# Attended-sum tail work shared between the Vector, GpSimd and Scalar engines

A Trainium2 kernel in raw Bass, reviewed for correctness before it was run.

## The reference

~~~python
import numpy as np
import jax
import jax.numpy as jnp
def _softmax(x, axis=-1):
    return jax.nn.softmax(x, axis=axis)
def _gelu(x):
    return jax.nn.gelu(x, approximate=True)
def _silu(x):
    return jax.nn.silu(x)
def _sigmoid(x):
    return jax.nn.sigmoid(x)
def _layernorm(x, axis=-1, eps=1e-05):
    m = jnp.mean(x, axis=axis, keepdims=True)
    v = jnp.var(x, axis=axis, keepdims=True)
    return (x - m) / jnp.sqrt(v + eps)
def _scatter_add(tgt, idx, src, axis=0):
    return tgt.at[idx].add(src)
def _segment_sum(src, seg, n):
    return jax.ops.segment_sum(src, seg, n)
kernel_name = 'mk_rec_standalone_d1_rec_r8_1fd4c3'
def setup_inputs(seed: int=0):
    np.random.seed(seed)
    _w = jnp.asarray
    def _rec_inputs():
        import jax
        import jax.numpy as jnp
        _rk = jax.random.key(seed)
        r_candidate_features = -0.000928989 + 1.00043 * jax.random.normal(jax.random.fold_in(_rk, 1), (512, 128), jnp.float32)
        r_history_features = -7.74141e-05 + 0.99993 * jax.random.normal(jax.random.fold_in(_rk, 2), (512, 200, 128), jnp.float32)
        r_history_length = jax.random.randint(jax.random.fold_in(_rk, 3), (512,), 1, 201, jnp.int32)
        return (r_candidate_features, r_history_features, r_history_length)
    r_candidate_features, r_history_features, r_history_length = _rec_inputs()
    def _L0_rec_setup():
        import jax, jax.numpy as jnp
        import numpy as np
        B, S, F, E, A = (1024, 200, 128, 64, 64)
        H1, H2, H3 = (128, 64, 32)
        EPS = 1e-05
        def _bn(x, g, be, m, v):
            return (x - m) * jax.lax.rsqrt(v + EPS) * g + be
        key = jax.random.key(seed)
        ks = jax.random.split(key, 24)
        w = lambda k, shape: jax.random.normal(k, shape, dtype=jnp.float32) * 0.05
        inp = {'candidate_features': jax.random.normal(ks[0], (B, F), dtype=jnp.float32), 'history_features': jax.random.normal(ks[1], (B, S, F), dtype=jnp.float32), 'history_length': jax.random.randint(ks[2], (B,), 1, S + 1, dtype=jnp.int32), 'Wi': w(ks[3], (F, E)), 'bi': jnp.zeros((E,), jnp.float32), 'Wq': w(ks[4], (E, A)), 'Wk': w(ks[5], (E, A)), 'Wv': w(ks[6], (A,)), 'W1': w(ks[7], (3 * E, H1)), 'b1': jnp.zeros((H1,), jnp.float32), 'g1': jnp.ones((H1,), jnp.float32), 'be1': jnp.zeros((H1,), jnp.float32), 'm1': w(ks[8], (H1,)), 'v1': jax.random.uniform(ks[9], (H1,), jnp.float32, 0.5, 1.5), 'W2': w(ks[10], (H1, H2)), 'b2': jnp.zeros((H2,), jnp.float32), 'g2': jnp.ones((H2,), jnp.float32), 'be2': jnp.zeros((H2,), jnp.float32), 'm2': w(ks[11], (H2,)), 'v2': jax.random.uniform(ks[12], (H2,), jnp.float32, 0.5, 1.5), 'W3': w(ks[13], (H2, H3)), 'b3': jnp.zeros((H3,), jnp.float32), 'g3': jnp.ones((H3,), jnp.float32), 'be3': jnp.zeros((H3,), jnp.float32), 'm3': w(ks[14], (H3,)), 'v3': jax.random.uniform(ks[15], (H3,), jnp.float32, 0.5, 1.5), 'Wo': w(ks[16], (H3, 1)), 'bo': jnp.zeros((1,), jnp.float32)}
        return inp
    _L0_rec_all = _L0_rec_setup()
    _L0_rec_in = {k: v for k, v in _L0_rec_all.items() if k in ('Wi', 'bi', 'Wq', 'Wk', 'Wv', 'W1', 'b1', 'g1', 'be1', 'm1', 'v1', 'W2', 'b2', 'g2', 'be2', 'm2', 'v2', 'W3', 'b3', 'g3', 'be3', 'm3', 'v3', 'Wo', 'bo')}
    del _L0_rec_all
    return {'r_candidate_features': r_candidate_features, 'r_history_features': r_history_features, 'r_history_length': r_history_length, 'L0_rec_Wi': _L0_rec_in['Wi'], 'L0_rec_bi': _L0_rec_in['bi'], 'L0_rec_Wq': _L0_rec_in['Wq'], 'L0_rec_Wk': _L0_rec_in['Wk'], 'L0_rec_Wv': _L0_rec_in['Wv'], 'L0_rec_W1': _L0_rec_in['W1'], 'L0_rec_b1': _L0_rec_in['b1'], 'L0_rec_g1': _L0_rec_in['g1'], 'L0_rec_be1': _L0_rec_in['be1'], 'L0_rec_m1': _L0_rec_in['m1'], 'L0_rec_v1': _L0_rec_in['v1'], 'L0_rec_W2': _L0_rec_in['W2'], 'L0_rec_b2': _L0_rec_in['b2'], 'L0_rec_g2': _L0_rec_in['g2'], 'L0_rec_be2': _L0_rec_in['be2'], 'L0_rec_m2': _L0_rec_in['m2'], 'L0_rec_v2': _L0_rec_in['v2'], 'L0_rec_W3': _L0_rec_in['W3'], 'L0_rec_b3': _L0_rec_in['b3'], 'L0_rec_g3': _L0_rec_in['g3'], 'L0_rec_be3': _L0_rec_in['be3'], 'L0_rec_m3': _L0_rec_in['m3'], 'L0_rec_v3': _L0_rec_in['v3'], 'L0_rec_Wo': _L0_rec_in['Wo'], 'L0_rec_bo': _L0_rec_in['bo']}
def reference(r_candidate_features, r_history_features, r_history_length, L0_rec_Wi, L0_rec_bi, L0_rec_Wq, L0_rec_Wk, L0_rec_Wv, L0_rec_W1, L0_rec_b1, L0_rec_g1, L0_rec_be1, L0_rec_m1, L0_rec_v1, L0_rec_W2, L0_rec_b2, L0_rec_g2, L0_rec_be2, L0_rec_m2, L0_rec_v2, L0_rec_W3, L0_rec_b3, L0_rec_g3, L0_rec_be3, L0_rec_m3, L0_rec_v3, L0_rec_Wo, L0_rec_bo):
    import jax
    import jax.numpy as jnp
    def _L0_rec_ref(candidate_features, history_features, history_length, Wi, bi, Wq, Wk, Wv, W1, b1, g1, be1, m1, v1, W2, b2, g2, be2, m2, v2, W3, b3, g3, be3, m3, v3, Wo, bo):
        import jax, jax.numpy as jnp
        import numpy as np
        B, S, F, E, A = (1024, 200, 128, 64, 64)
        H1, H2, H3 = (128, 64, 32)
        EPS = 1e-05
        def _bn(x, g, be, m, v):
            return (x - m) * jax.lax.rsqrt(v + EPS) * g + be
        cand = candidate_features @ Wi + bi
        hist = history_features @ Wi + bi
        qh = cand @ Wq
        kh = hist @ Wk
        hidden = jax.nn.relu(qh[:, None, :] + kh)
        scores = hidden @ Wv
        seq = jnp.arange(hist.shape[1])
        mask = seq[None, :] < history_length[:, None]
        scores = jnp.where(mask, scores, -1000000000.0)
        attn = jax.nn.softmax(scores, axis=1)
        interest = jnp.einsum('bs,bse->be', attn, hist)
        lens = history_length[:, None].astype(hist.dtype)
        avg = jnp.sum(hist * mask[:, :, None], axis=1) / lens
        x = jnp.concatenate([interest, cand, avg], axis=1)
        x = jax.nn.relu(_bn(x @ W1 + b1, g1, be1, m1, v1))
        x = jax.nn.relu(_bn(x @ W2 + b2, g2, be2, m2, v2))
        x = jax.nn.relu(_bn(x @ W3 + b3, g3, be3, m3, v3))
        logits = x @ Wo + bo
        return jax.nn.sigmoid(logits)[:, 0]
    y = _L0_rec_ref(r_candidate_features, r_history_features, r_history_length, L0_rec_Wi, L0_rec_bi, L0_rec_Wq, L0_rec_Wk, L0_rec_Wv, L0_rec_W1, L0_rec_b1, L0_rec_g1, L0_rec_be1, L0_rec_m1, L0_rec_v1, L0_rec_W2, L0_rec_b2, L0_rec_g2, L0_rec_be2, L0_rec_m2, L0_rec_v2, L0_rec_W3, L0_rec_b3, L0_rec_g3, L0_rec_be3, L0_rec_m3, L0_rec_v3, L0_rec_Wo, L0_rec_bo)
    return y
_drawn_inputs = setup_inputs
def setup_inputs(seed=0):
    import zlib
    import numpy as np
    out = dict(_drawn_inputs(seed))
    spreads = {'L0_rec_bi': (0.0, 0.8),
     'L0_rec_b1': (0.0, 2.0),
     'L0_rec_g1': (1.0, 0.6),
     'L0_rec_be1': (0.0, 0.8),
     'L0_rec_b2': (0.0, 2.0),
     'L0_rec_g2': (1.0, 0.6),
     'L0_rec_be2': (0.0, 2.0),
     'L0_rec_b3': (0.0, 2.0),
     'L0_rec_g3': (1.0, 0.6),
     'L0_rec_be3': (0.0, 2.0)}
    factors = {'r_candidate_features': 8.0,
     'r_history_features': 8.0,
     'L0_rec_Wi': 8.0,
     'L0_rec_Wq': 8.0,
     'L0_rec_Wk': 8.0,
     'L0_rec_Wv': 8.0,
     'L0_rec_W1': 8.0,
     'L0_rec_m1': 37.767,
     'L0_rec_v1': 8.0,
     'L0_rec_W2': 8.0,
     'L0_rec_m2': 64.0,
     'L0_rec_v2': 8.0,
     'L0_rec_W3': 8.0,
     'L0_rec_m3': 64.0,
     'L0_rec_v3': 8.0,
     'L0_rec_Wo': 3.724}
    for name, (base, spread) in spreads.items():
        noise = np.random.default_rng([zlib.crc32(name.encode()), seed]).standard_normal(out[name].shape)
        drawn = base * np.exp(spread * noise) if base else spread * noise
        out[name] = jnp.asarray(drawn.astype(out[name].dtype))
    for name, factor in factors.items():
        out[name] = (out[name] * factor).astype(out[name].dtype)
    return out
~~~

## The kernel before

This version passed the check below.

~~~python
from contextlib import ExitStack
import concourse.bass as bass
from concourse import mybir
F32 = mybir.dt.float32
BF16 = mybir.dt.bfloat16
I32 = mybir.dt.int32
ALU = mybir.AluOpType
ACT = mybir.ActivationFunctionType
USERS, SEQ, FEAT, EMB = 512, 200, 128, 64
HID1, HID2, HID3 = 128, 64, 32
BN_EPS = 1e-05
MASKED = -1e30
HALF = USERS // 2
QUADS = HALF // 2
QCOLS = 2 * SEQ
UNITS = QUADS // 2
SB_QUADS = 8
SB_UNITS = SB_QUADS // 2
UNIT_PAIRS = 4
SUPERBLOCKS = QUADS // SB_QUADS
LAST = SUPERBLOCKS - 1
LOAD_SLOTS = 6
KEPT_SLOTS = 20
HID_SLOTS = 2 * SB_QUADS
DELAY = 9
SCORE_AT = SB_UNITS + 1
MAX_AT = SCORE_AT + 1
WARMUPS = 8
MORE_WARMUPS = 6
GAP_WARMUPS = 4
TAIL_WARMUPS = 3
COPIES = 3
TILE_ROWS = 8
FREE_AT = UNITS - DELAY
PART_UNITS = UNITS - 8
MLP_PARTS = (slice(0, UNIT_PAIRS * PART_UNITS), slice(UNIT_PAIRS * PART_UNITS, HALF))
PARAM_COLS = {}
_at = 0
for _name, _width in (("wi", EMB), ("wiT", FEAT), ("wk2", 2 * EMB), ("wq2", 2 * EMB), ("bi", 1), ("wv", 1),
                      ("keep1", 1), ("keep2", 1), ("row", 1), ("w1", 3 * HID1), ("w2", HID2), ("w3", HID3), ("wo", 1),
                      ("bo", 1), ("b", 3), ("g", 3), ("be", 3), ("m", 3), ("v", 3)):
    PARAM_COLS[_name] = (_at, _width)
    _at += _width
PARAMS = _at
EARLY = PARAM_COLS["w1"][0]
def build(nc, hist_dram, cand_dram, params_dram, lens_dram, out_dram):
    with ExitStack() as ctx:
        def sb(name, shape, dt=F32):
            return ctx.enter_context(nc.sbuf_tensor(name, shape, dt))
        def psum(name, shape):
            return ctx.enter_context(nc.psum_tensor(name, shape, F32))
        def sem(name):
            return ctx.enter_context(nc.semaphore(name))
        params = sb("params", [128, PARAMS])
        def param(name, rows=slice(0, 128)):
            at, width = PARAM_COLS[name]
            return params[rows, at:at + width]
        def key_weights(h):
            at = PARAM_COLS["wk2"][0]
            return params[64 * h:64 * h + 64, at:at + EMB]
        history = sb("history", [128, LOAD_SLOTS, 2, 4, SEQ])
        candT = sb("candT", [128, 2, QUADS, 2])
        row_item = sb("row_item", [128, 2 * TILE_ROWS, EMB])
        warmup = sb("warmup", [128, QCOLS], BF16)
        lens_raw = sb("lens_raw", [128, HALF + SUPERBLOCKS], I32)
        lens = sb("lens", [128, HALF + SUPERBLOCKS])
        pair_len = lens[:, 0:HALF]
        row_len = lens[:, HALF:HALF + SUPERBLOCKS]
        folded = sb("folded", [128, EMB])
        wv_rows = sb("wv_rows", [128, 2, 4, 32])
        cand = sb("cand", [128, HALF])
        query_bias = sb("query_bias", [128, 1])
        query = sb("query", [128, HALF])
        item = sb("item", [128, SEQ])
        spread = sb("spread", [128, 2 * TILE_ROWS, EMB], BF16)
        hidden = sb("hidden", [128, HID_SLOTS, 2, SEQ])
        kept = sb("kept", [128, KEPT_SLOTS, 2, SEQ])
        scratch = sb("scratch", [128, 2, 2, SEQ])
        mask_bias = sb("mask_bias", [128, 2, SEQ])
        scores = sb("scores", [128, 2, SEQ])
        neg_max = sb("neg_max", [128, 2])
        weights = sb("weights", [128, 2, SEQ])
        weight_sum = sb("weight_sum", [128, 2])
        inv_sum = sb("inv_sum", [128, 2])
        part_a = sb("part_a", [128, SEQ], BF16)
        part_b = sb("part_b", [128, SEQ], BF16)
        attn = sb("attn", [128, SEQ])
        rest = sb("rest", [128, SEQ])
        parts = sb("parts", [128, 2, SEQ], BF16)
        hist_sum = sb("hist_sum", [128, HALF])
        attended = sb("attended", [128, HALF])
        interest = sb("interest", [128, HALF])
        average = sb("average", [128, HALF])
        inv_len = sb("inv_len", [128, HALF])
        count = sb("count", [128, HALF])
        bn_scale = sb("bn_scale", [128, 3])
        bn_shift = sb("bn_shift", [128, 3])
        bn_power = sb("bn_power", [128, 3])
        x1 = sb("x1", [HID1, 2, HALF])
        x2 = sb("x2", [HID2, 2, HALF])
        x3 = sb("x3", [HID3, 2, HALF])
        table_loader = sb("table_loader", [1, 1])
        result = sb("result", [1, 2, HALF])
        hist_ps = psum("hist_ps", [128, 2, 512])
        key_ps = psum("key_ps", [128, 2, 512])
        score_ps = psum("score_ps", [128, 2, 512])
        attn_ps = psum("attn_ps", [128, 2, 512])
        w1 = param("w1").rearrange("p (c n) -> p c n", c=3)
        z1 = hist_ps[:, :, 0:HALF]
        z2, z3, z4 = (score_ps[0:n, bank, :].rearrange("p (h n) -> p h n", h=2)
                      for n, bank in ((HID2, 0), (HID3, 0), (1, 1)))
        def attn_banks(unit):
            return key_ps if unit >= FREE_AT and unit % 2 == 1 else attn_ps
        def key_banks(unit):
            return hist_ps if unit == UNITS - 1 else key_ps
        warmup_cleared = sem("warmup_cleared")
        early_landed = sem("early_landed")
        late_landed = sem("late_landed")
        cand_landed = sem("cand_landed")
        lens_landed = sem("lens_landed")
        batch_landed = [sem(f"batch_landed{i}") for i in range(LOAD_SLOTS)]
        first_quad_landed = sem("first_quad_landed")
        item_made = sem("item_made")
        row_item_made = sem("row_item_made")
        spread_made = sem("spread_made")
        wv_steps = sem("wv_steps")
        wv_ready = sem("wv_ready")
        lens_ready = sem("lens_ready")
        folded_product = sem("folded_product")
        folded_ready = sem("folded_ready")
        bias_product = sem("bias_product")
        bias_ready = sem("bias_ready")
        query_product = sem("query_product")
        query_ready = sem("query_ready")
        cand_product = sem("cand_product")
        cand_ready = sem("cand_ready")
        hist_ready = sem("hist_ready")
        masked_summed = sem("masked_summed")
        key_ready = sem("key_ready")
        relu_done = sem("relu_done")
        scored = sem("scored")
        mask_ready = sem("mask_ready")
        max_ready = sem("max_ready")
        exp_done = sem("exp_done")
        inv_ready = sem("inv_ready")
        split_steps = sem("split_steps")
        parts_ready = sem("parts_ready")
        attn_spread = sem("attn_spread")
        attn_summed = sem("attn_summed")
        bn_steps = sem("bn_steps")
        bn_ready = sem("bn_ready")
        count_ready = sem("count_ready")
        inv_len_ready = sem("inv_len_ready")
        mean_steps = sem("mean_steps")
        average_ready = sem("average_ready")
        interest_ready = sem("interest_ready")
        z1_ready = sem("z1_ready")
        x1_ready = sem("x1_ready")
        z2_ready = sem("z2_ready")
        x2_ready = sem("x2_ready")
        z3_ready = sem("z3_ready")
        x3_ready = sem("x3_ready")
        z4_ready = sem("z4_ready")
        result_ready = sem("result_ready")
        result_stored = sem("result_stored")
        block = ctx.enter_context(nc.Block())
        def wait(eng, semaphore, value):
            if value > 0:
                eng.wait_ge(semaphore, value)
        @block.sync
        def _(sp):
            def load(unit):
                wait(sp, hist_ready, 2 * (unit - LOAD_SLOTS + 1))
                slot = unit % LOAD_SLOTS
                sp.dma_start(history[:, slot, :, :, :].rearrange("f h p s -> f (h p s)"),
                             hist_dram[unit, :, :]).then_inc(batch_landed[slot], 16)
            hist_quads = hist_dram[0, :, :].rearrange("f (h p s) -> f h p s", h=2, p=4)
            sp.dma_start(history[:, 0, :, 0:2, :], hist_quads[:, :, 0:2, :]).then_inc(first_quad_landed, 16)
            sp.dma_start(history[:, 0, :, 2:4, :], hist_quads[:, :, 2:4, :]).then_inc(batch_landed[0], 16)
            sp.dma_start(candT[:, :, :, :].rearrange("f h g v -> f (h g v)"), cand_dram).then_inc(cand_landed, 16)
            for unit in range(1, UNITS):
                load(unit)
                if unit == LOAD_SLOTS - 1:
                    sp.dma_start(params[:, EARLY:PARAMS], params_dram[:, EARLY:PARAMS]).then_inc(late_landed, 16)
            sp.wait_ge(result_ready, 2)
            sp.dma_start(out_dram.rearrange("(a n) -> a n", a=1), result[:, :, :].rearrange("a h n -> a (h n)")).then_inc(result_stored, 16)
            sp.wait_ge(result_stored, 16)
        @block.gpsimd
        def _(pool):
            pool.iota(item[:, :], pattern=[[1, SEQ]], base=0, channel_multiplier=0,
                      allow_small_or_imprecise_dtypes=True).then_inc(item_made, 1)
            pool.iota(row_item[:, :, :], pattern=[[1, 2 * TILE_ROWS], [0, EMB]], base=0, channel_multiplier=0,
                      allow_small_or_imprecise_dtypes=True).then_inc(row_item_made, 1)
            pool.memset(wv_rows[:, :, :, :], 0.0).then_inc(wv_steps, 1)
            pool.wait_ge(wv_steps, 1)
            for v in range(2):
                wv_view = wv_rows[:, v, :, :].rearrange("p k (c n) -> p k c n", n=TILE_ROWS)
                for j in range(2):
                    rows = wv_view[64 * j:64 * j + 64, :, 0:COPIES, :]
                    pool.affine_select(out=rows, in_=rows, compare_op=ALU.not_equal, fill=1.0, base=j ^ v,
                                       pattern=[[2, 4], [0, COPIES], [-1, TILE_ROWS]],
                                       channel_multiplier=0).then_inc(wv_steps, 1)
            pool.wait_ge(wv_steps, 5)
            pool.wait_ge(early_landed, 16)
            pool.tensor_scalar(wv_rows[:, :, :, :], wv_rows[:, :, :, :], param("wv"), 1.0, ALU.mult, ALU.mult).then_inc(wv_ready, 1)
            pool.wait_ge(row_item_made, 1)
            pool.tensor_scalar(spread[:, :, :], row_item[:, :, :], param("row"), 1.0,
                               ALU.is_equal, ALU.mult).then_inc(spread_made, 1)
            def mask(j):
                wait(pool, max_ready, j - 1)
                pool.tensor_scalar(mask_bias[:, j % 2, :], item[:, :], row_len[:, j:j + 1], MASKED,
                                   ALU.is_ge, ALU.mult).then_inc(mask_ready, 1)
            def split(j):
                bank = j % 2
                done = 4 * j
                pool.wait_ge(inv_ready, j + 1)
                wait(pool, parts_ready, j)
                pool.tensor_scalar(attn[:, :], weights[:, bank, :], inv_sum[:, bank:bank + 1], 1.0,
                                   ALU.mult, ALU.mult).then_inc(split_steps, 1)
                pool.tensor_scalar(part_a[:, :], weights[:, bank, :], inv_sum[:, bank:bank + 1], param("keep1"),
                                   ALU.mult, ALU.mult).then_inc(split_steps, 1)
                pool.wait_ge(split_steps, done + 2)
                pool.tensor_tensor(rest[:, :], attn[:, :], part_a[:, :], ALU.subtract).then_inc(split_steps, 1)
                pool.wait_ge(split_steps, done + 3)
                pool.tensor_scalar(part_b[:, :], rest[:, :], param("keep2"), 1.0,
                                   ALU.mult, ALU.mult).then_inc(split_steps, 1)
                pool.wait_ge(split_steps, done + 4)
                wait(pool, attn_spread, SB_UNITS * (j - 1))
                pool.tensor_tensor(parts[:, bank, :], rest[:, :], part_b[:, :], ALU.subtract).then_inc(parts_ready, 1)
            pool.wait_ge(lens_ready, 1)
            mask(0)
            mask(1)
            pool.tensor_scalar(count[:, :], pair_len, float(SEQ), 0.0, ALU.min, ALU.max).then_inc(count_ready, 1)
            pool.wait_ge(late_landed, 16)
            pool.memset(bn_power[:, :], -0.5).then_inc(bn_steps, 1)
            pool.tensor_scalar(bn_scale[:, :], param("v"), BN_EPS, None, ALU.add).then_inc(bn_steps, 1)
            pool.tensor_tensor(bn_shift[:, :], param("b"), param("m"), ALU.subtract).then_inc(bn_steps, 1)
            pool.wait_ge(bn_steps, 3)
            pool.tensor_tensor(bn_scale[:, :], bn_scale[:, :], bn_power[:, :], ALU.pow).then_inc(bn_steps, 1)
            pool.wait_ge(bn_steps, 4)
            pool.tensor_tensor(bn_scale[:, :], bn_scale[:, :], param("g"), ALU.mult).then_inc(bn_steps, 1)
            pool.wait_ge(bn_steps, 5)
            pool.tensor_tensor(bn_shift[:, :], bn_shift[:, :], bn_scale[:, :], ALU.mult).then_inc(bn_steps, 1)
            pool.wait_ge(bn_steps, 6)
            pool.tensor_tensor(bn_shift[:, :], bn_shift[:, :], param("be"), ALU.add).then_inc(bn_ready, 1)
            for j in range(LAST):
                split(j)
                if j + 2 <= LAST:
                    mask(j + 2)
        @block.scalar
        def _(act):
            def relu(unit):
                act.wait_ge(key_ready, unit + 1)
                wait(act, scored, unit // SB_UNITS - 1)
                banks = key_banks(unit)
                for at in range(2):
                    g = 2 * unit + at
                    for v in range(2):
                        act.activation(hidden[:, g % HID_SLOTS, v, :], banks[:, v, at * SEQ:(at + 1) * SEQ], ACT.Relu,
                                       bias=query[:, 2 * g + v:2 * g + v + 1]).then_inc(relu_done, 1)
            def exponent(j):
                bank = j % 2
                act.wait_ge(max_ready, j + 1)
                wait(act, parts_ready, j - 1)
                act.activation(weights[:, bank, :], scores[:, bank, :], ACT.Exp, bias=neg_max[:, bank:bank + 1], scale=-1.0,
                               accum_out=weight_sum[:, bank:bank + 1]).then_inc(exp_done, 1)
            def mlp_stage(n, stage):
                pairs = MLP_PARTS[n]
                if stage == 1:
                    act.wait_ge(bn_ready, 1)
                    act.wait_ge(z1_ready, n + 1)
                    act.activation(x1[:, :, pairs], z1[:, :, pairs], ACT.Relu, bias=bn_shift[:, 0:1],
                                   scale=bn_scale[:, 0:1]).then_inc(x1_ready, 1)
                if stage == 2:
                    act.wait_ge(z2_ready, n + 1)
                    act.activation(x2[:, :, pairs], z2[:, :, pairs], ACT.Relu, bias=bn_shift[0:HID2, 1:2],
                                   scale=bn_scale[0:HID2, 1:2]).then_inc(x2_ready, 1)
                if stage == 3:
                    act.wait_ge(z3_ready, n + 1)
                    act.activation(x3[:, :, pairs], z3[:, :, pairs], ACT.Relu, bias=bn_shift[0:HID3, 2:3],
                                   scale=bn_scale[0:HID3, 2:3]).then_inc(x3_ready, 1)
                if stage == 4:
                    act.wait_ge(z4_ready, n + 1)
                    act.activation(result[:, :, pairs], z4[:, :, pairs], ACT.Sigmoid,
                                   bias=param("bo", slice(0, 1))).then_inc(result_ready, 1)
            act.dma_start(params[:, 0:EARLY], params_dram[:, 0:EARLY]).then_inc(early_landed, 16)
            act.dma_start(lens_raw[:, :], lens_dram).then_inc(lens_landed, 16)
            act.wait_ge(bias_product, 1)
            act.activation(query_bias[:, :], attn_ps[:, 1, 0:1], ACT.Copy).then_inc(bias_ready, 1)
            act.wait_ge(query_product, 1)
            act.wait_ge(bias_ready, 1)
            act.activation(query[:, :], attn_ps[:, 0, 0:HALF], ACT.Identity, bias=query_bias[:, 0:1]).then_inc(query_ready, 1)
            act.wait_ge(cand_product, 1)
            act.activation(cand[:, :], score_ps[:, 0, 0:HALF], ACT.Identity, bias=param("bi")).then_inc(cand_ready, 1)
            act.wait_ge(query_ready, 1)
            for unit in range(UNITS):
                j, at = divmod(unit + 1 - MAX_AT, SB_UNITS)
                relu(unit)
                if at == 0 and j >= 0:
                    exponent(j)
            exponent(LAST)
            act.activation(table_loader[:, :], param("bo", slice(0, 1)), ACT.Sigmoid)
            for stage in range(1, 4):
                mlp_stage(0, stage)
            mlp_stage(1, 1)
            mlp_stage(1, 2)
            mlp_stage(0, 4)
            mlp_stage(1, 3)
            mlp_stage(1, 4)
        @block.tensor
        def _(pe):
            def keep_busy(bank=1):
                pe.matmul(score_ps[:, bank, 0:QCOLS], warmup[:, 0:128], warmup[:, :], start=True, stop=True)
            def queries():
                for name in ("wk2", "wq2"):
                    product = pe.matmul(attn_ps[:, 1, 0:1], param(name, slice(0, EMB)), param("bi", slice(0, EMB)),
                                        start=(name == "wk2"), stop=(name == "wq2"))
                product.then_inc(bias_product, 1)
                pe.wait_ge(cand_landed, 16)
                pe.wait_ge(folded_ready, 1)
                by_column = attn_ps[:, 0, 0:HALF].rearrange("p (g v) -> p g v", v=2)
                for v in range(2):
                    for j in range(2):
                        product = pe.matmul(by_column[64 * j:64 * j + 64, :, v], folded[:, :], candT[:, j ^ v, :, v],
                                            start=True, stop=True)
                product.then_inc(query_product, 1)
                for h in range(2):
                    product = pe.matmul(score_ps[64 * h:64 * h + 64, 0, 0:HALF], param("wi"),
                                        candT[:, h, :, :].rearrange("f g v -> f (g v)"), start=True, stop=True)
                product.then_inc(cand_product, 1)
            def project(g):
                unit, at = divmod(g, 2)
                slot = unit % LOAD_SLOTS
                if g == 0:
                    pe.wait_ge(first_quad_landed, 16)
                elif at == 0 or g == 1:
                    pe.wait_ge(batch_landed[slot], 16 * (unit // LOAD_SLOTS + 1))
                wait(pe, masked_summed, 2 * (g - 1))
                for h in range(2):
                    product = pe.matmul(hist_ps[64 * h:64 * h + 64, g % 2, 0:QCOLS], param("wi"),
                                        history[:, slot, h, 2 * at:2 * at + 2, :].rearrange("f p s -> f (p s)"),
                                        start=True, stop=True)
                product.then_inc(hist_ready, 1)
            def keys(unit):
                first = 2 * unit % KEPT_SLOTS
                pe.wait_ge(masked_summed, 4 * (unit + 1))
                if unit < UNITS - 1:
                    wait(pe, relu_done, 4 * unit)
                banks = key_banks(unit)
                for j in range(2):
                    for h in range(2):
                        product = pe.matmul(banks[64 * j:64 * j + 64, h ^ j, 0:QCOLS], key_weights(h),
                                            kept[64 * h:64 * h + 64, first:first + 2, h ^ j, :], start=True, stop=True)
                product.then_inc(key_ready, 1)
            def score(j):
                pe.wait_ge(relu_done, 2 * SB_QUADS * (j + 1))
                wait(pe, max_ready, j - 1)
                for k in range(4):
                    for c in range(4):
                        quad = (SB_QUADS * j + 2 * k + c // 2) % HID_SLOTS
                        product = pe.matmul(score_ps[32 * c:32 * c + 32, j % 2, 0:SEQ], wv_rows[:, c % 2, k, :],
                                            hidden[:, quad, c % 2, :], start=(k == 0), stop=(k == 3))
                product.then_inc(scored, 1)
            def spread_attn(unit):
                j, k = divmod(unit, SB_UNITS)
                if k == 0:
                    pe.wait_ge(parts_ready, j + 1)
                if unit == FREE_AT:
                    pe.wait_ge(relu_done, 4 * (UNITS - 1))
                else:
                    wait(pe, attn_summed, UNIT_PAIRS * (unit - 1 if unit > FREE_AT else unit))
                banks = attn_banks(unit)
                for v in range(2):
                    for at in range(2):
                        rows = slice(64 * at, 64 * at + 64)
                        for h in range(2):
                            product = pe.matmul(banks[64 * h:64 * h + 64, at, v * SEQ:(v + 1) * SEQ],
                                                spread[rows, TILE_ROWS * v + 2 * k + h, :], parts[rows, j % 2, :],
                                                start=True, stop=True)
                product.then_inc(attn_spread, 1)
            def mlp_stage(n, stage):
                pairs = MLP_PARTS[n]
                if stage == 0:
                    pe.wait_ge(late_landed, 16)
                    pe.wait_ge(average_ready, n + 1)
                    for c, x in ((1, cand), (2, average)):
                        for h in range(2):
                            rows = slice(64 * h, 64 * h + 64)
                            pe.matmul(z1[:, h, pairs], w1[rows, c, :], x[rows, pairs],
                                      start=(c == 1), stop=False, skip_group_check=True)
                if stage == 1:
                    pe.wait_ge(interest_ready, n + 1)
                    for h in range(2):
                        rows = slice(64 * h, 64 * h + 64)
                        product = pe.matmul(z1[:, h, pairs], w1[rows, 0, :], interest[rows, pairs],
                                            start=False, stop=True, skip_group_check=True)
                    product.then_inc(z1_ready, 1)
                if stage == 2:
                    pe.wait_ge(x1_ready, n + 1)
                    pe.matmul(z2[:, :, pairs], param("w2"), x1[:, :, pairs], start=True, stop=True).then_inc(z2_ready, 1)
                if stage == 3:
                    pe.wait_ge(x2_ready, n + 1)
                    pe.matmul(z3[:, :, pairs], param("w3", slice(0, HID2)), x2[:, :, pairs],
                              start=True, stop=True).then_inc(z3_ready, 1)
                if stage == 4:
                    pe.wait_ge(max_ready, SUPERBLOCKS)
                    pe.wait_ge(x3_ready, n + 1)
                    pe.matmul(z4[:, :, pairs], param("wo", slice(0, HID3)), x3[:, :, pairs],
                              start=True, stop=True).then_inc(z4_ready, 1)
            pe.wait_ge(warmup_cleared, 1)
            for _ in range(WARMUPS):
                keep_busy()
            pe.wait_ge(early_landed, 16)
            pe.matmul(attn_ps[:, 0, 0:EMB], param("wiT", slice(0, EMB)), param("wq2", slice(0, EMB))[:, 0:EMB],
                      start=True, stop=True).then_inc(folded_product, 1)
            for _ in range(MORE_WARMUPS):
                keep_busy()
            for unit in range(UNITS):
                project(2 * unit)
                if unit == 0:
                    for _ in range(GAP_WARMUPS):
                        keep_busy()
                project(2 * unit + 1)
                if unit == 0:
                    queries()
                j, at = divmod(unit - SCORE_AT, SB_UNITS)
                if at == 0 and j >= 0:
                    if j == 0:
                        pe.wait_ge(wv_ready, 1)
                        pe.wait_ge(cand_ready, 1)
                    score(j)
                if unit >= 1:
                    keys(unit - 1)
                if unit >= DELAY:
                    if unit == DELAY:
                        pe.wait_ge(spread_made, 1)
                        pe.wait_ge(query_ready, 1)
                    spread_attn(unit - DELAY)
            first = UNITS - DELAY
            keys(UNITS - 1)
            spread_attn(first)
            spread_attn(first + 1)
            spread_attn(first + 2)
            pe.wait_ge(max_ready, LAST)
            for _ in range(TAIL_WARMUPS):
                keep_busy((LAST + 1) % 2)
            score(LAST)
            spread_attn(first + 3)
            spread_attn(first + 4)
            mlp_stage(0, 0)
            mlp_stage(0, 1)
            spread_attn(first + 5)
            spread_attn(first + 6)
            mlp_stage(0, 2)
            spread_attn(first + 7)
            mlp_stage(0, 3)
            spread_attn(first + 8)
            mlp_stage(1, 0)
            mlp_stage(0, 4)
            for stage in range(1, 5):
                mlp_stage(1, stage)
        @block.vector
        def _(dve):
            def masked_sum(g):
                dve.wait_ge(hist_ready, g + 1)
                wait(dve, attn_summed, 2 * (g - KEPT_SLOTS + 1))
                for u in range(2):
                    col = 2 * g + u
                    dve.scalar_tensor_tensor(out=kept[:, g % KEPT_SLOTS, u, :], in0=item[:, :], scalar=pair_len[:, col:col + 1],
                                             in1=hist_ps[:, g % 2, u * SEQ:(u + 1) * SEQ], op0=ALU.is_lt, op1=ALU.mult,
                                             accum_out=hist_sum[:, col:col + 1]).then_inc(masked_summed, 1)
            def attended_sum(unit, pairs=range(UNIT_PAIRS)):
                dve.wait_ge(attn_spread, unit + 1)
                banks = attn_banks(unit)
                for c in pairs:
                    at, v = divmod(c, 2)
                    q = 2 * unit + at
                    col = UNIT_PAIRS * unit + c
                    wait(dve, attn_summed, col - 3)
                    dve.tensor_tensor_reduce(scratch[:, at, v, :], banks[:, at, v * SEQ:(v + 1) * SEQ], kept[:, q % KEPT_SLOTS, v, :],
                                             1.0, 0.0, ALU.mult, ALU.add, attended[:, col:col + 1]).then_inc(attn_summed, 1)
            def maximum(j):
                bank = j % 2
                dve.wait_ge(scored, j + 1)
                dve.wait_ge(mask_ready, j + 1)
                wait(dve, exp_done, j - 1)
                dve.tensor_tensor_reduce(scores[:, bank, :], score_ps[:, bank, 0:SEQ], mask_bias[:, bank, :], -1.0, 3e38,
                                         ALU.add, ALU.min, neg_max[:, bank:bank + 1]).then_inc(max_ready, 1)
            def invert(j):
                bank = j % 2
                dve.wait_ge(exp_done, j + 1)
                dve.reciprocal(inv_sum[:, bank:bank + 1], weight_sum[:, bank:bank + 1]).then_inc(inv_ready, 1)
            def mean(n):
                pairs = MLP_PARTS[n]
                dve.wait_ge(masked_summed, pairs.stop)
                dve.scalar_tensor_tensor(out=average[:, pairs], in0=count[:, pairs], scalar=param("bi"),
                                         in1=hist_sum[:, pairs], op0=ALU.mult, op1=ALU.add).then_inc(mean_steps, 1)
                dve.wait_ge(mean_steps, 1 + n)
                dve.tensor_tensor(average[:, pairs], average[:, pairs], inv_len[:, pairs],
                                  ALU.mult).then_inc(average_ready, 1)
            def store_interest(n):
                pairs = MLP_PARTS[n]
                dve.wait_ge(attn_summed, pairs.stop)
                dve.tensor_scalar(interest[:, pairs], attended[:, pairs], param("bi"), None,
                                  ALU.add).then_inc(interest_ready, 1)
            dve.memset(warmup[:, :], 0.0).then_inc(warmup_cleared, 1)
            dve.wait_ge(folded_product, 1)
            dve.tensor_copy(folded[:, :], attn_ps[:, 0, 0:EMB]).then_inc(folded_ready, 1)
            dve.wait_ge(lens_landed, 16)
            dve.tensor_copy(lens[:, :], lens_raw[:, :]).then_inc(lens_ready, 1)
            dve.wait_ge(lens_ready, 1)
            dve.wait_ge(item_made, 1)
            for unit in range(UNITS):
                masked_sum(2 * unit)
                j, at = divmod(unit - MAX_AT - 1, SB_UNITS)
                if at == 0 and j >= 0:
                    invert(j)
                masked_sum(2 * unit + 1)
                j, at = divmod(unit - MAX_AT, SB_UNITS)
                if at == 0 and j >= 0:
                    maximum(j)
                if unit >= DELAY:
                    attended_sum(unit - DELAY)
                if unit == 3:
                    dve.reciprocal(inv_len[:, :], pair_len).then_inc(inv_len_ready, 1)
                if unit == PART_UNITS + 2:
                    dve.wait_ge(early_landed, 16)
                    dve.wait_ge(count_ready, 1)
                    dve.wait_ge(inv_len_ready, 1)
                    mean(0)
            first = UNITS - DELAY
            attended_sum(first)
            attended_sum(first + 1)
            store_interest(0)
            mean(1)
            attended_sum(first + 2)
            maximum(LAST)
            attended_sum(first + 3)
            invert(LAST)
            bank = LAST % 2
            inverse = inv_sum[:, bank:bank + 1]
            done = 4 * LAST
            dve.wait_ge(parts_ready, LAST)
            dve.wait_ge(inv_ready, LAST + 1)
            dve.tensor_scalar(attn[:, :], weights[:, bank, :], inverse, None, ALU.mult).then_inc(split_steps, 1)
            dve.tensor_scalar(part_a[:, :], weights[:, bank, :], inverse, param("keep1"),
                              ALU.mult, ALU.mult).then_inc(split_steps, 1)
            attended_sum(first + 4, (0,))
            dve.wait_ge(split_steps, done + 2)
            dve.tensor_tensor(rest[:, :], attn[:, :], part_a[:, :], ALU.subtract).then_inc(split_steps, 1)
            attended_sum(first + 4, (1,))
            dve.wait_ge(split_steps, done + 3)
            dve.tensor_scalar(part_b[:, :], rest[:, :], param("keep2"), None, ALU.mult).then_inc(split_steps, 1)
            attended_sum(first + 4, (2,))
            dve.wait_ge(split_steps, done + 4)
            dve.wait_ge(attn_spread, SB_UNITS * (LAST - 1))
            dve.tensor_tensor(parts[:, bank, :], rest[:, :], part_b[:, :], ALU.subtract).then_inc(parts_ready, 1)
            attended_sum(first + 4, (3,))
            for unit in range(first + 5, UNITS):
                attended_sum(unit)
            store_interest(1)
def kernel(**inputs):
    import numpy as np
    import concourse.bacc as bacc
    from concourse.bass_utils import run_bass_kernel_spmd
    take = {name: np.ascontiguousarray(value) for name, value in inputs.items()}
    hist = take["r_history_features"].reshape(2, UNITS, 4, SEQ, FEAT).transpose(1, 4, 0, 2, 3)
    hist = np.ascontiguousarray(hist).reshape(UNITS, FEAT, 2 * 4 * SEQ)
    cand = take["r_candidate_features"].reshape(2, QUADS, 2, FEAT).transpose(3, 0, 1, 2)
    cand = np.ascontiguousarray(cand).reshape(FEAT, USERS)
    length = take["r_history_length"]
    lens = np.zeros((128, HALF + SUPERBLOCKS), length.dtype)
    lens[0:64, 0:HALF] = length[0:HALF]
    lens[64:128, 0:HALF] = length[HALF:USERS]
    rows = length.reshape(2, SUPERBLOCKS, SB_UNITS, 2, 2).transpose(3, 4, 2, 0, 1).reshape(4, TILE_ROWS, SUPERBLOCKS)
    row_view = lens[:, HALF:].reshape(4, 32, SUPERBLOCKS)
    for copy in range(COPIES):
        row_view[:, TILE_ROWS * copy:TILE_ROWS * (copy + 1)] = rows
    lens[:, HALF:] = row_view.reshape(128, SUPERBLOCKS)
    params = np.zeros((128, PARAMS), np.float32)
    def put(name, value, column=0, halves=1):
        at = PARAM_COLS[name][0] + column
        value = value.reshape(value.shape[0], -1)
        n, width = value.shape
        for h in range(halves):
            params[64 * h:64 * h + n, at:at + width] = value
    put("wi", take["L0_rec_Wi"])
    put("wiT", take["L0_rec_Wi"].T)
    for name, source in (("wk2", "Wk"), ("wq2", "Wq")):
        for copy in range(2):
            put(name, take[f"L0_rec_{source}"], copy * EMB, halves=2)
    for name, source in (("bi", "bi"), ("wv", "Wv")):
        put(name, take[f"L0_rec_{source}"], halves=2)
    row_copy = np.arange(128) % 32 // TILE_ROWS
    put("keep1", (row_copy >= 1).astype(np.float32))
    put("keep2", (row_copy >= 2).astype(np.float32))
    put("row", np.where(row_copy < COPIES, np.arange(128) // 32 % 2 * TILE_ROWS + np.arange(128) % TILE_ROWS, -1).astype(np.float32))
    for c in range(3):
        put("w1", take["L0_rec_W1"][EMB * c:EMB * (c + 1)], c * HID1, halves=2)
    put("w2", take["L0_rec_W2"])
    put("w3", take["L0_rec_W3"])
    put("wo", take["L0_rec_Wo"])
    put("bo", take["L0_rec_bo"])
    for layer in range(3):
        for name in ("b", "g", "be", "m", "v"):
            put(name, take[f"L0_rec_{name}{layer + 1}"], layer)
    nc = bacc.Bacc("TRN2", target_bir_lowering=False, num_devices=1)
    arrays = {"history_dram": hist, "candidates_dram": cand, "parameters_dram": params, "lengths_dram": lens}
    aps = [nc.dram_tensor(name, a.shape, mybir.dt.from_np(a.dtype), kind="ExternalInput").ap()
           for name, a in arrays.items()]
    out = nc.dram_tensor("probability", (USERS,), F32, kind="ExternalOutput").ap()
    build(nc, *aps, out)
    return run_bass_kernel_spmd(nc, [arrays], core_ids=[0]).results[0]["probability"]
~~~

## The change

In the last units of the kernel the Vector engine is the busy one, because it multiplies the spread attention by the kept history and sums each of four pairs per unit. The change hands the fourth pair of each of the final eight units to the other engines: GpSimd multiplies into `help_product`, and the Scalar engine sums that product into the right column of `attended` through `accum_out`. Two new semaphores, `help_multiplied` and `help_summed`, order the hand-over. `sums_before` restates the Vector engine's counts now that late units contribute three sums instead of four.

~~~diff
--- before.py
+++ after.py
@@ -31,8 +31,10 @@
 TAIL_WARMUPS = 3
 COPIES = 3
 TILE_ROWS = 8
 FREE_AT = UNITS - DELAY
+HELP_AT = FREE_AT + 1
+HELPED = UNITS - HELP_AT
 PART_UNITS = UNITS - 8
 MLP_PARTS = (slice(0, UNIT_PAIRS * PART_UNITS), slice(UNIT_PAIRS * PART_UNITS, HALF))
 PARAM_COLS = {}
 _at = 0
@@ -88,8 +90,10 @@
         rest = sb("rest", [128, SEQ])
         parts = sb("parts", [128, 2, SEQ], BF16)
         hist_sum = sb("hist_sum", [128, HALF])
         attended = sb("attended", [128, HALF])
+        help_product = sb("help_product", [128, 2, SEQ])
+        help_copy = sb("help_copy", [128, SEQ])
         interest = sb("interest", [128, HALF])
         average = sb("average", [128, HALF])
         inv_len = sb("inv_len", [128, HALF])
         count = sb("count", [128, HALF])
@@ -146,8 +150,10 @@
         split_steps = sem("split_steps")
         parts_ready = sem("parts_ready")
         attn_spread = sem("attn_spread")
         attn_summed = sem("attn_summed")
+        help_multiplied = sem("help_multiplied")
+        help_summed = sem("help_summed")
         bn_steps = sem("bn_steps")
         bn_ready = sem("bn_ready")
         count_ready = sem("count_ready")
         inv_len_ready = sem("inv_len_ready")
@@ -163,8 +169,10 @@
         z4_ready = sem("z4_ready")
         result_ready = sem("result_ready")
         result_stored = sem("result_stored")
         block = ctx.enter_context(nc.Block())
+        def sums_before(unit):
+            return UNIT_PAIRS * unit - max(0, unit - HELP_AT)
         def wait(eng, semaphore, value):
             if value > 0:
                 eng.wait_ge(semaphore, value)
         @block.sync
@@ -246,8 +254,14 @@
             for j in range(LAST):
                 split(j)
                 if j + 2 <= LAST:
                     mask(j + 2)
+            for n in range(HELPED):
+                unit = HELP_AT + n
+                pool.wait_ge(attn_spread, unit + 1)
+                wait(pool, help_summed, n - 1)
+                pool.tensor_tensor(help_product[:, n % 2, :], attn_banks(unit)[:, 1, SEQ:2 * SEQ],
+                                   kept[:, (2 * unit + 1) % KEPT_SLOTS, 1, :], ALU.mult).then_inc(help_multiplied, 1)
         @block.scalar
         def _(act):
             def relu(unit):
                 act.wait_ge(key_ready, unit + 1)
@@ -284,8 +298,13 @@
                     act.activation(result[:, :, pairs], z4[:, :, pairs], ACT.Sigmoid,
                                    bias=param("bo", slice(0, 1))).then_inc(result_ready, 1)
             act.dma_start(params[:, 0:EARLY], params_dram[:, 0:EARLY]).then_inc(early_landed, 16)
             act.dma_start(lens_raw[:, :], lens_dram).then_inc(lens_landed, 16)
+            def help_sum(n):
+                col = UNIT_PAIRS * (HELP_AT + n) + UNIT_PAIRS - 1
+                act.wait_ge(help_multiplied, n + 1)
+                act.activation(help_copy[:, :], help_product[:, n % 2, :], ACT.Copy,
+                               accum_out=attended[:, col:col + 1]).then_inc(help_summed, 1)
             act.wait_ge(bias_product, 1)
             act.activation(query_bias[:, :], attn_ps[:, 1, 0:1], ACT.Copy).then_inc(bias_ready, 1)
             act.wait_ge(query_product, 1)
             act.wait_ge(bias_ready, 1)
@@ -297,12 +316,21 @@
                 j, at = divmod(unit + 1 - MAX_AT, SB_UNITS)
                 relu(unit)
                 if at == 0 and j >= 0:
                     exponent(j)
+            help_sum(0)
             exponent(LAST)
             act.activation(table_loader[:, :], param("bo", slice(0, 1)), ACT.Sigmoid)
-            for stage in range(1, 4):
-                mlp_stage(0, stage)
+            help_sum(1)
+            help_sum(2)
+            mlp_stage(0, 1)
+            help_sum(3)
+            help_sum(4)
+            mlp_stage(0, 2)
+            help_sum(5)
+            help_sum(6)
+            mlp_stage(0, 3)
+            help_sum(7)
             mlp_stage(1, 1)
             mlp_stage(1, 2)
             mlp_stage(0, 4)
             mlp_stage(1, 3)
@@ -367,9 +395,11 @@
                     pe.wait_ge(parts_ready, j + 1)
                 if unit == FREE_AT:
                     pe.wait_ge(relu_done, 4 * (UNITS - 1))
                 else:
-                    wait(pe, attn_summed, UNIT_PAIRS * (unit - 1 if unit > FREE_AT else unit))
+                    last = unit - 2 if unit > FREE_AT else unit - 1
+                    wait(pe, attn_summed, sums_before(last + 1))
+                    wait(pe, help_multiplied, last + 1 - HELP_AT)
                 banks = attn_banks(unit)
                 for v in range(2):
                     for at in range(2):
                         rows = slice(64 * at, 64 * at + 64)
@@ -469,15 +499,18 @@
                     dve.scalar_tensor_tensor(out=kept[:, g % KEPT_SLOTS, u, :], in0=item[:, :], scalar=pair_len[:, col:col + 1],
                                              in1=hist_ps[:, g % 2, u * SEQ:(u + 1) * SEQ], op0=ALU.is_lt, op1=ALU.mult,
                                              accum_out=hist_sum[:, col:col + 1]).then_inc(masked_summed, 1)
             def attended_sum(unit, pairs=range(UNIT_PAIRS)):
+                if unit >= HELP_AT:
+                    pairs = [c for c in pairs if c < UNIT_PAIRS - 1]
                 dve.wait_ge(attn_spread, unit + 1)
                 banks = attn_banks(unit)
                 for c in pairs:
                     at, v = divmod(c, 2)
                     q = 2 * unit + at
                     col = UNIT_PAIRS * unit + c
-                    wait(dve, attn_summed, col - 3)
+                    if unit > 0:
+                        dve.wait_ge(attn_summed, sums_before(unit - 1) + c + 1)
                     dve.tensor_tensor_reduce(scratch[:, at, v, :], banks[:, at, v * SEQ:(v + 1) * SEQ], kept[:, q % KEPT_SLOTS, v, :],
                                              1.0, 0.0, ALU.mult, ALU.add, attended[:, col:col + 1]).then_inc(attn_summed, 1)
             def maximum(j):
                 bank = j % 2
@@ -499,9 +532,10 @@
                 dve.tensor_tensor(average[:, pairs], average[:, pairs], inv_len[:, pairs],
                                   ALU.mult).then_inc(average_ready, 1)
             def store_interest(n):
                 pairs = MLP_PARTS[n]
-                dve.wait_ge(attn_summed, pairs.stop)
+                dve.wait_ge(attn_summed, sums_before(pairs.stop // UNIT_PAIRS))
+                wait(dve, help_summed, pairs.stop // UNIT_PAIRS - HELP_AT)
                 dve.tensor_scalar(interest[:, pairs], attended[:, pairs], param("bi"), None,
                                   ALU.add).then_inc(interest_ready, 1)
             dve.memset(warmup[:, :], 0.0).then_inc(warmup_cleared, 1)
             dve.wait_ge(folded_product, 1)
~~~

## The check

The check is the build for the chip, then a run in the instruction-level simulator with its race detector on. The run must end, and the outputs must be finite and agree with the reference within bounds. The ways it can end:

A. it passes
B. a data race: two accesses to the same memory (SBUF, PSUM or DRAM) that nothing orders, a PSUM bank conflict among them
C. a semaphore race: a wait that different increments can meet, or an increment or clear that is not ordered with a wait and can change what the wait sees
D. deadlock or hang: instructions wait on each other for ever, whether the build finds the cycle, the simulator stops, or the run times out
E. NaN or inf turns up in an output or on the way
F. wrong values: finite, but they differ from the reference by more than the check allows
G. a read of memory that was never written or still holds another tile's data, or an access out of bounds
H. the build refuses the kernel: no space, an operand or instruction that the hardware rules do not allow, or a check of the builder such as low-precision accumulation
I. the chip stops the program with an error

## The review, before the run

Constants: `UNITS` = 64, `FREE_AT` = 55, `HELP_AT` = 56, `HELPED` = 8, `LAST` = 15.

**Operand placement (least trust).** The new GpSimd instruction is `pool.tensor_tensor(help_product[:, n % 2, :], attn_banks(unit)[:, 1, SEQ:2 * SEQ], kept[...], ALU.mult)`. `attn_banks` returns `key_ps` or `attn_ps`, and both come from `psum(...)`, that is `nc.psum_tensor`. The first input is therefore in PSUM for all eight trips: `attn_ps` for even units 56 to 62, `key_ps` for odd units 57 to 63.

The Trainium skill's page "PSUM — Partial Sum Buffer" says that GpSimd has no read or write path to PSUM, and that the back end's verifier rejects any GpSimd instruction with a PSUM operand. Nothing copies the slice to SBUF first.

Every GpSimd operand in the earlier version is in SBUF, among them `weights`, `attn`, `rest`, `parts`, `item`, `spread`, `params`. That version's pass is thus no evidence for this instruction. The refusal depends on neither data nor timing.

**Vector counts.** `sums_before(64)` = 256 − 8 = 248. Units 0–55 give 224 increments and units 56–63 give 24, so the total matches. For units up to 56 the new scratch wait equals the old `col - 3`. For unit 57 it is 224 + c + 1, exactly unit 56's c-th sum. The split call `attended_sum(first + 4, (3,))` is unit 59 and becomes an empty loop after a satisfied wait. Safe.

**PSUM reuse by the PE.** Unit 58 overwrites the `attn_ps` of unit 56. It waits for `sums_before(57)` = 227 and `help_multiplied` ≥ 1. Unit 63 overwrites the `key_ps` of unit 61, waiting for 242 and 6. Unit 55 keeps its `relu_done` wait. Safe.

**`help_product`.** Two slots. Product n waits `help_summed` ≥ n − 1, so sum n − 2 has finished with its slot. `help_sum(n)` waits `help_multiplied` ≥ n + 1. Safe.

**`kept`.** Helped quads are 113, 115, …, 127. No later masked sum replaces those slots. Safe.

**`attended`.** The Scalar engine writes columns 227, 231, …, 255, all in the second MLP part. `store_interest(1)` waits for 248 sums and `help_summed` ≥ 8. `store_interest(0)` needs only 224 sums. Safe.

**Deadlock.** `help_sum(0)` stands before `exponent(LAST)` and needs unit 56. The PE issues unit 56 before `score(LAST)`, and its parts are those of superblock 14, already split by GpSimd. `help_sum(1)` and `help_sum(2)` need units 57 and 58. The PE issues both before it waits for `x1_ready`. `help_sum(5)` and `help_sum(6)` need units 61 and 62, which are issued before `mlp_stage(0, 3)` on the PE. `help_sum(7)` needs unit 63, issued after that stage, whose `x2_ready` comes earlier on the Scalar engine. No cycle found.

**Races behind the first fault.** `help_copy` has one slot. Consecutive `help_sum` calls rewrite it with no wait on the preceding `help_summed`; the GpSimd back-pressure proves only sum n − 2. The Vector code waits before it reuses `scratch`, so a strict detector could report this same-engine overwrite. Also, GpSimd's slice and the Vector engine's c = 2 slice share a PSUM bank with nothing between them. Both matter only if the kernel reaches the simulator.

**Shapes and numerics.** All three operands of the multiply are [128, 200] fp32. The Copy with `accum_out` sums 200 products in fp32, as the Vector reduction did. The two new buffers cost 2,400 bytes per partition, and by a rough total SBUF still has room.

A: 2%, B: 5%, C: 1%, D: 1%, E: 0.5%, F: 1%, G: 0.5%, H: 88%, I: 1%.

Forecast: H.

## The result

The version was refused by the build.

~~~text
ValueError: I-410 (InstTensorTensor): ins[0], tensor 'attn_ps', is in PSUM, which the Pool engine (nc.gpsimd) cannot read or write, and the compiler refuses it. Issue this instruction on nc.vector or nc.scalar, or give it a tensor in SBUF
  line 646, in kernel: build(nc, *aps, out)
  line 196, in build: @block.gpsimd
  line 262, in _: pool.tensor_tensor(help_product[:, n % 2, :], attn_banks(unit)[:, 1, SEQ:2 * SEQ],
~~~

## The repair

A later version passed the same check. Against the failing version:

~~~diff
--- before.py
+++ after.py
@@ -32,8 +32,7 @@
 COPIES = 3
 TILE_ROWS = 8
 FREE_AT = UNITS - DELAY
-HELP_AT = FREE_AT + 1
-HELPED = UNITS - HELP_AT
+HELPED = (UNITS - 8, UNITS - 4, UNITS - 2)
 PART_UNITS = UNITS - 8
 MLP_PARTS = (slice(0, UNIT_PAIRS * PART_UNITS), slice(UNIT_PAIRS * PART_UNITS, HALF))
 PARAM_COLS = {}
@@ -91,8 +90,9 @@
         parts = sb("parts", [128, 2, SEQ], BF16)
         hist_sum = sb("hist_sum", [128, HALF])
         attended = sb("attended", [128, HALF])
+        help_attn = sb("help_attn", [128, 2, SEQ])
         help_product = sb("help_product", [128, 2, SEQ])
-        help_copy = sb("help_copy", [128, SEQ])
+        help_out = sb("help_out", [128, 2, SEQ])
         interest = sb("interest", [128, HALF])
         average = sb("average", [128, HALF])
         inv_len = sb("inv_len", [128, HALF])
@@ -151,6 +151,7 @@
         parts_ready = sem("parts_ready")
         attn_spread = sem("attn_spread")
         attn_summed = sem("attn_summed")
+        help_copied = sem("help_copied")
         help_multiplied = sem("help_multiplied")
         help_summed = sem("help_summed")
         bn_steps = sem("bn_steps")
@@ -170,8 +171,10 @@
         result_ready = sem("result_ready")
         result_stored = sem("result_stored")
         block = ctx.enter_context(nc.Block())
+        def helped_before(unit):
+            return sum(u < unit for u in HELPED)
         def sums_before(unit):
-            return UNIT_PAIRS * unit - max(0, unit - HELP_AT)
+            return UNIT_PAIRS * unit - 2 * helped_before(unit)
         def wait(eng, semaphore, value):
             if value > 0:
                 eng.wait_ge(semaphore, value)
@@ -255,12 +258,11 @@
                 split(j)
                 if j + 2 <= LAST:
                     mask(j + 2)
-            for n in range(HELPED):
-                unit = HELP_AT + n
-                pool.wait_ge(attn_spread, unit + 1)
-                wait(pool, help_summed, n - 1)
-                pool.tensor_tensor(help_product[:, n % 2, :], attn_banks(unit)[:, 1, SEQ:2 * SEQ],
-                                   kept[:, (2 * unit + 1) % KEPT_SLOTS, 1, :], ALU.mult).then_inc(help_multiplied, 1)
+            for n, unit in enumerate(HELPED):
+                pool.wait_ge(help_copied, n + 1)
+                wait(pool, help_summed, 2 * n)
+                pool.tensor_tensor(help_product[:, :, :], help_attn[:, :, :], kept[:, (2 * unit + 1) % KEPT_SLOTS, :, :],
+                                   ALU.mult).then_inc(help_multiplied, 1)
         @block.scalar
         def _(act):
             def relu(unit):
@@ -299,11 +301,18 @@
                                    bias=param("bo", slice(0, 1))).then_inc(result_ready, 1)
             act.dma_start(params[:, 0:EARLY], params_dram[:, 0:EARLY]).then_inc(early_landed, 16)
             act.dma_start(lens_raw[:, :], lens_dram).then_inc(lens_landed, 16)
+            def help_copy(n):
+                unit = HELPED[n]
+                act.wait_ge(attn_spread, unit + 1)
+                wait(act, help_multiplied, n)
+                act.activation(help_attn[:, :, :].rearrange("p v s -> p (v s)"), attn_banks(unit)[:, 1, 0:QCOLS],
+                               ACT.Copy).then_inc(help_copied, 1)
             def help_sum(n):
-                col = UNIT_PAIRS * (HELP_AT + n) + UNIT_PAIRS - 1
                 act.wait_ge(help_multiplied, n + 1)
-                act.activation(help_copy[:, :], help_product[:, n % 2, :], ACT.Copy,
-                               accum_out=attended[:, col:col + 1]).then_inc(help_summed, 1)
+                for v in range(2):
+                    col = UNIT_PAIRS * HELPED[n] + 2 + v
+                    act.activation(help_out[:, v, :], help_product[:, v, :], ACT.Copy,
+                                   accum_out=attended[:, col:col + 1]).then_inc(help_summed, 1)
             act.wait_ge(bias_product, 1)
             act.activation(query_bias[:, :], attn_ps[:, 1, 0:1], ACT.Copy).then_inc(bias_ready, 1)
             act.wait_ge(query_product, 1)
@@ -317,19 +326,17 @@
                 relu(unit)
                 if at == 0 and j >= 0:
                     exponent(j)
+            help_copy(0)
             help_sum(0)
             exponent(LAST)
             act.activation(table_loader[:, :], param("bo", slice(0, 1)), ACT.Sigmoid)
+            mlp_stage(0, 1)
+            help_copy(1)
+            mlp_stage(0, 2)
             help_sum(1)
+            help_copy(2)
+            mlp_stage(0, 3)
             help_sum(2)
-            mlp_stage(0, 1)
-            help_sum(3)
-            help_sum(4)
-            mlp_stage(0, 2)
-            help_sum(5)
-            help_sum(6)
-            mlp_stage(0, 3)
-            help_sum(7)
             mlp_stage(1, 1)
             mlp_stage(1, 2)
             mlp_stage(0, 4)
@@ -398,7 +405,7 @@
                 else:
                     last = unit - 2 if unit > FREE_AT else unit - 1
                     wait(pe, attn_summed, sums_before(last + 1))
-                    wait(pe, help_multiplied, last + 1 - HELP_AT)
+                    wait(pe, help_copied, helped_before(last + 1))
                 banks = attn_banks(unit)
                 for v in range(2):
                     for at in range(2):
@@ -500,8 +507,8 @@
                                              in1=hist_ps[:, g % 2, u * SEQ:(u + 1) * SEQ], op0=ALU.is_lt, op1=ALU.mult,
                                              accum_out=hist_sum[:, col:col + 1]).then_inc(masked_summed, 1)
             def attended_sum(unit, pairs=range(UNIT_PAIRS)):
-                if unit >= HELP_AT:
-                    pairs = [c for c in pairs if c < UNIT_PAIRS - 1]
+                if unit in HELPED:
+                    pairs = range(2)
                 dve.wait_ge(attn_spread, unit + 1)
                 banks = attn_banks(unit)
                 for c in pairs:
@@ -509,7 +516,7 @@
                     q = 2 * unit + at
                     col = UNIT_PAIRS * unit + c
                     if unit > 0:
-                        dve.wait_ge(attn_summed, sums_before(unit - 1) + c + 1)
+                        dve.wait_ge(attn_summed, sums_before(unit - 1) + (c + 1 if c < 2 or unit - 1 not in HELPED else 0))
                     dve.tensor_tensor_reduce(scratch[:, at, v, :], banks[:, at, v * SEQ:(v + 1) * SEQ], kept[:, q % KEPT_SLOTS, v, :],
                                              1.0, 0.0, ALU.mult, ALU.add, attended[:, col:col + 1]).then_inc(attn_summed, 1)
             def maximum(j):
@@ -534,7 +541,7 @@
             def store_interest(n):
                 pairs = MLP_PARTS[n]
                 dve.wait_ge(attn_summed, sums_before(pairs.stop // UNIT_PAIRS))
-                wait(dve, help_summed, pairs.stop // UNIT_PAIRS - HELP_AT)
+                wait(dve, help_summed, 2 * helped_before(pairs.stop // UNIT_PAIRS))
                 dve.tensor_scalar(interest[:, pairs], attended[:, pairs], param("bi"), None,
                                   ALU.add).then_inc(interest_ready, 1)
             dve.memset(warmup[:, :], 0.0).then_inc(warmup_cleared, 1)
~~~

## Which parts matter

Each of these was run through the same check:

- only the part of the repair at lines 154 to 174 (from `help_multiplied = sem("help_multiplied")`) of the failing version: was refused by the build, as before
- only the part of the repair at lines 320 to 332 (from `help_sum(0)`) of the failing version: was refused by the build, as before
- the repair without its part at lines 320 to 332 (from `help_sum(0)`) of the failing version: was refused by the build ("IndexError: tuple index out of range /   line 655, in kernel: build(nc, *aps, out) /   line 266, in build: @block.scalar")

## Why

The fault is one operand of the new GpSimd instruction:

`pool.tensor_tensor(help_product[:, n % 2, :], attn_banks(unit)[:, 1, SEQ:2 * SEQ],`

`attn_banks` returns either `key_ps` or `attn_ps`, and both are made by `psum(...)`, which calls `nc.psum_tensor`. `UNITS` is 64, `FREE_AT` is 55 and `HELP_AT` is 56. On the first trip n = 0 and unit = 56, which is even, so `attn_banks` returns `attn_ps`. The message names that tensor as `ins[0]`. An odd unit would have named `key_ps`, so the refusal fits the first trip.

The trace shows the error raised at line 262, inside the body under `@block.gpsimd`. The Scalar, Tensor and Vector bodies stand later in `build`, so this run says nothing about them.

The repair puts an SBUF buffer between PSUM and GpSimd. `help_copy(n)` on the Scalar engine copies `attn_banks(unit)[:, 1, 0:QCOLS]` into `help_attn`. GpSimd waits on `help_copied` and multiplies `help_attn[:, :, :]` by `kept`. This is a cure: GpSimd no longer touches PSUM, as the message itself advises ("give it a tensor in SBUF").

Some lines are companions that the new path needs:
- the `help_copied` semaphore and the `help_attn` buffer;
- the PE wait `wait(pe, help_copied, helped_before(last + 1))`, because for a helped unit the Scalar copy is now the last read of bank 1;
- the calls of `help_copy` in the Scalar program.

The runs of parts agree. The part at lines 154 to 174 brings only the semaphore and the count helpers, and the build refused the kernel as before. The part at lines 320 to 332 changes only the sequence of calls in the Scalar program (it adds the `help_copy` calls, drops five `help_sum` calls and moves others), and the result was the same. Both leave the GpSimd read of PSUM in place.

The repair without lines 320 to 332 stopped elsewhere, under `@block.scalar`, with "IndexError: tuple index out of range". The GpSimd body had therefore been accepted. `HELPED` then has three entries, while the old sequence still calls `help_sum(3)`, which reads `HELPED[3]`. That part also holds the `help_copy` calls that fill `help_attn`, so the new path needs it, but it is not what gets the GpSimd instruction accepted.

Other lines do not bear on the refusal: helping three units (56, 60 and 62) where there were eight, taking pairs 2 and 3 where there was only pair 3, the new `sums_before`, and two slots in `help_out`.

The choice of pairs does matter for safety. For a helped unit the Scalar engine reads bank 1 and the Vector engine sums pairs 0 and 1 from bank 0. A smaller repair that copied only pair 3 would leave the Vector engine's pair 2 in the same bank, with nothing ordering the two reads (not run).

The evidence does not settle whether the eight-unit schedule with such a copy would pass, or whether the single-slot `help_copy` buffer would have been reported as a race. In the repair, `wait(pool, help_summed, 2 * n)` makes each product wait for every earlier sum, which also orders the rewrites of `help_out`.

## On a chip

The program would not reach a chip: by the Trainium skill's page "PSUM — Partial Sum Buffer", the compiler back end's verifier refuses such an instruction, and GpSimd has no PSUM read port at all. The check thus reports a real limit of the hardware; what silicon would do with the instruction is not shown.

## The review in hindsight

The review was right about both the letter and the cause. The deciding step traced `attn_banks(unit)` back to its allocation: "both come from `psum(...)`, that is `nc.psum_tensor`". It then asked whether anything moved the slice to SBUF, and found "Nothing copies the slice to SBUF first."

It also noted that every GpSimd operand in the earlier version was in SBUF, so the earlier pass could not vouch for the new instruction.

The semaphore counts and the deadlock walk were not exercised, because the build stopped in the GpSimd body. Its remark that GpSimd's slice and the Vector engine's c = 2 slice share a bank points at a hazard that a Scalar engine copy of only pair 3 would have kept, and the repair separates those banks. Its deadlock walk does not mention `help_sum(3)` and `help_sum(4)`. The units they need, 59 and 60, are issued on the PE before its `mlp_stage(0, 2)`, so the gap changes nothing.

## What to carry to other kernels

When work moves from the Vector engine to GpSimd, trace each operand back to its allocation, through any helper that picks a buffer, before counting semaphores. GpSimd cannot read or write PSUM, so the data must first be copied to SBUF by the Scalar or Vector engine, and any reuse of the PSUM bank must wait for that copy as well as for every other read of the bank. When two engines then share the evacuation, give them different PSUM banks or order them, since simultaneous reads by two engines of one bank and quadrant also collide.
